# A change to a kernel

A Trainium2 kernel in Tile for eight cores. Each change is traced through the code before it is run; then its result is given, and at the end why.

## The inputs

From the reference program:

~~~python
kernel_name = 'mk_prb_d1_jaxref_r4_2d5e0e'
~~~

The reference program's inputs, by name, type and shape, before any split over the cores:

~~~text
L0_attn_x: bfloat16 [2, 2048, 512]
L0_attn_Wq: bfloat16 [16, 32, 32]
L0_attn_Wdkv: bfloat16 [16, 128, 32]
L0_attn_Wuk: bfloat16 [16, 128, 32]
L0_attn_Wuv: bfloat16 [16, 128, 32]
L0_attn_ln_g: bfloat16 [16, 128]
L0_attn_ln_b: bfloat16 [16, 128]
L0_attn_Wo_h: bfloat16 [16, 32, 32]
L0_attn_Wo: bfloat16 [512, 512]
L0_attn_bo: bfloat16 [512]
L0_ffn_gate_w: bfloat16 [512, 8]
L0_ffn_gate_b: bfloat16 [8]
L0_ffn_expert_w: bfloat16 [8, 512, 512]
L0_ffn_expert_b: bfloat16 [8, 512]
~~~

## The kernel

This version passes the check below.

~~~python
import math
import concourse.bass as bass
from concourse import mybir
F32 = mybir.dt.float32
BF = mybir.dt.bfloat16
AF = mybir.ActivationFunctionType
ALU = mybir.AluOpType
AX = mybir.AxisListType
ET = mybir.EngineType
RG = [list(range(8))]
EPS = 1e-5
def input_shard_spec():
    hd = ("core_a", "core_b")
    return {
        "L0_attn_x": ("hbm", None, None),
        "L0_attn_Wq": (hd, None, None),
        "L0_attn_Wdkv": (hd, None, None),
        "L0_attn_Wuk": (hd, None, None),
        "L0_attn_Wuv": (hd, None, None),
        "L0_attn_ln_g": (hd, None),
        "L0_attn_ln_b": (hd, None),
        "L0_attn_Wo_h": (hd, None, None),
    }
def kernel(tc, ins, outs):
    from contextlib import ExitStack
    with ExitStack() as ctx:
        _body(ctx, tc, ins, outs)
def _body(ctx, tc, ins, outs):
    nc = tc.nc
    x = ins["L0_attn_x"]
    out = outs[0]
    const = ctx.enter_context(tc.sbuf_pool(name="const", bufs=1))
    work = ctx.enter_context(tc.sbuf_pool(name="work", bufs=3))
    pp = ctx.enter_context(tc.sbuf_pool(name="pp", bufs=8))
    ps_sc = ctx.enter_context(tc.psum_pool(name="ps_sc", bufs=3))
    ps_acc = ctx.enter_context(tc.psum_pool(name="ps_acc", bufs=1))
    ps_f = ctx.enter_context(tc.psum_pool(name="ps_f", bufs=1))
    xb = [const.tile([128, 4, 512], BF, name=f"xb{c}") for c in range(4)]
    def load_xb(c, eng=None, n0=0, n1=4):
        (eng or nc.sync).dma_start(
            out=xb[c][:, n0:n1, :],
            in_=x[0, 512 * c + 128 * n0 : 512 * c + 128 * n1, :].rearrange("(n p) d -> p n d", p=128),
        )
    def wload(name, pat, shape, eng=None):
        t = const.tile(shape, BF, name=name)
        (eng or nc.sync).dma_start(out=t[:], in_=pat)
        return t
    load_xb(0, nc.sync, 0, 2)
    pid = nc.partition_id()
    bsel = pid % 2
    gsel = pid // 2
    xo_all = const.tile([128, 4, 512], BF, name="xo_all")
    nc.scalar.dma_start(
        out=xo_all[:].rearrange("p c (o d) -> p c o d", o=1),
        in_=x[0, :, :].rearrange("(c g p) d -> p c g d", c=4, p=128)[:, :, bass.ds(gsel, 1), :],
    )
    nc.scalar.preload_act_table_set("natural_log_exp_and_others")
    wd = wload("wd", ins["L0_attn_Wdkv"][:, :, :].rearrange("h l d -> l h d"), [128, 4, 32])
    g4 = wload("g4", ins["L0_attn_ln_g"][:, :], [4, 128])
    load_xb(0, nc.sync, 2, 4)
    wuk = wload("wuk", ins["L0_attn_Wuk"][:, :, :].rearrange("h l d -> l h d"), [128, 4, 32])
    wq = wload("wq", ins["L0_attn_Wq"][:, :, :].rearrange("h i j -> (h i) j"), [128, 32])
    wuv = wload("wuv", ins["L0_attn_Wuv"][:, :, :].rearrange("h l d -> l h d"), [128, 4, 32])
    woh = wload("woh", ins["L0_attn_Wo_h"][:, :, :].rearrange("h i j -> (h i) j"), [128, 32])
    b4 = wload("b4", ins["L0_attn_ln_b"][:, :], [4, 128])
    load_xb(1)
    bo = wload("bo", ins["L0_attn_bo"][:].partition_broadcast(128), [128, 512])
    gw = wload("gw", ins["L0_ffn_gate_w"][:, :].rearrange("(k p) e -> p k e", p=128), [128, 4, 8])
    gb = wload("gb", ins["L0_ffn_gate_b"][:].partition_broadcast(128), [128, 8])
    we = [None] * 8
    be = [None] * 8
    ew = ins["L0_ffn_expert_w"]
    def load_we(e):
        we[e] = wload(f"we{e}", ew[e, :, :].rearrange("(k p) o -> p k o", p=128), [128, 4, 512])
        be[e] = wload(f"be{e}", ins["L0_ffn_expert_b"][e, :].partition_broadcast(128), [128, 512])
    load_we(0)
    def bulk_loads():
        nonlocal wo
        gate = const.tile([128, 24], F32, name="bulk_gate")
        nc.sync.dma_start(out=gate[:], in_=mr[:].rearrange("p n k -> p (n k)"))
        load_we(1)
        load_we(2)
        load_xb(2)
        load_we(3)
        load_we(4)
        wo = wload("wo", ins["L0_attn_Wo"][:, :].rearrange("(n p) f -> p n f", p=128), [128, 4, 512])
        load_we(5)
        load_we(6)
        load_xb(3)
        load_we(7)
    wo = None
    ctx.enter_context(tc.manual_schedule(engines={ET.PE, ET.Activation, ET.DVE, ET.Pool, ET.SP}))
    ident = const.tile([128, 128], BF, name="ident")
    nc.gpsimd.memset(ident[:], 0.0)
    nc.gpsimd.affine_select(
        out=ident[:], in_=ident[:], compare_op=ALU.not_equal, fill=1.0, base=0,
        pattern=[[-1, 128]], channel_multiplier=1,
    )
    epst = const.tile([128, 1], F32, name="epst")
    nc.vector.memset(epst[:], EPS)
    bm = const.tile([128, 128], BF, name="bm")
    nc.vector.memset(bm[:], 0.0)
    bm4 = const.tile([128, 4], BF, name="bm4")
    nc.vector.memset(bm4[:], 0.0)
    for h in range(4):
        nc.vector.memset(bm[32 * h : 32 * h + 32, 32 * h : 32 * h + 32], 1.0)
        nc.vector.memset(bm4[32 * h : 32 * h + 32, h : h + 1], 1.0)
    ones = const.tile([128, 128], BF, name="ones")
    nc.vector.memset(ones[:], 1.0)
    cen = const.tile([128, 128], BF, name="cen")
    nc.vector.tensor_scalar(cen[:], ident[:], 1.0, -1.0 / 128, ALU.mult, ALU.add)
    xnT = const.tile([128, 2048], BF, name="xnT")
    kT = const.tile([128, 2048], BF, name="kT")
    qT = const.tile([128, 2048], BF, name="qT")
    V = const.tile([128, 16, 4, 33], BF, name="V")
    mv = const.tile([128, 4, 2], F32, name="mv")
    rr = const.tile([128, 4], F32, name="rr")
    rl = const.tile([128, 4], F32, name="rl")
    mvo = const.tile([128, 3, 2], F32, name="mvo")
    rlo = const.tile([128, 3], F32, name="rlo")
    mro = const.tile([128, 3, 2], F32, name="mro")
    mre = const.tile([128, 8, 6], F32, name="mre")
    mr = const.tile([128, 12, 2], F32, name="mr")
    xn = const.tile([128, 16, 128], BF, name="xn")
    kk = const.tile([128, 16, 4, 32], BF, name="kk")
    pr = const.tile([128, 2048], BF, name="pr")
    snd = [const.tile([128, 8, 128], BF, name=f"snd{e}") for e in range(4)]
    rcv = [const.tile([128, 8, 128], BF, name=f"rcv{e}") for e in range(4)]
    res = [const.tile([128, 512], BF, name=f"res{e}") for e in range(4)]
    evr = [const.tile([128, 8, 512], BF, name=f"evr{e}") for e in range(4)]
    def scratch():
        return ps_sc.tile([128, 2, 512], F32, name="sc", tag="sc")
    def sF():
        return ps_f.tile([128, 512], F32, name="ft", tag="ft")[:]
    def sA():
        return ps_acc.tile([128, 512], F32, name="acc", tag="acc")[:]
    def sS():
        return scratch()[:, 0, :]
    def st_stats(n):
        st = work.tile([128, 6], F32, name="st")
        nc.vector.bn_stats(st[:], xb[n // 4][:, n % 4, :])
        nc.vector.bn_aggr(mv[:, n, :], st[:])
    def st_rsq(n0, n1):
        nc.scalar.activation(rl[:, n0:n1], mv[:, n0:n1, 1], AF.Ln, bias=epst[:])
        nc.scalar.activation(rr[:, n0:n1], rl[:, n0:n1], AF.Exp, scale=-0.5)
    def so_stats(c):
        st = work.tile([128, 6], F32, name="st")
        nc.vector.bn_stats(st[:], xo_all[:, c, :])
        nc.vector.bn_aggr(mvo[:, c - 1, :], st[:])
    def so_rsq():
        nc.vector.tensor_copy(mro[:, :, 0], mvo[:, :, 0])
        nc.scalar.activation(rlo[:], mvo[:, :, 1], AF.Ln, bias=epst[:])
        nc.scalar.activation(mro[:, :, 1], rlo[:], AF.Exp, scale=-0.5)
    def so_gather():
        with tc.collective(replica_groups=RG, shared_outs=[mre[:]], sems=1) as cc:
            (sem,) = cc.sems
            inc = cc.remote_dma_broadcast_einops(
                mre[:], mro[:].rearrange("p c k -> p (c k)"), remote_sem=sem, repeat="R p f -> S p R f"
            )
            cc.wait_inc(sem, inc, acquire=[mre[:]])
    def so_pick():
        nc.vector.tensor_copy(
            mr[:].rearrange("p (c g) k -> p g c k", c=3),
            mre[:].rearrange("p (g b) (c k) -> p g b c k", b=2, c=3)[:, :, bass.ds(bsel, 1), :, :].rearrange(
                "p g b c k -> p g (b c) k"
            ),
        )
    def st_xn(n0, n1, eng=None):
        for n in range(n0, n1):
            m_, r_ = (mv[:, n, 0:1], rr[:, n : n + 1]) if n < 4 else (mr[:, n - 4, 0:1], mr[:, n - 4, 1:2])
            (eng or nc.vector).tensor_scalar(
                xn[:, n, :], xb[n // 4][:, n % 4, bass.ds(gsel * 128, 128)], m_, r_,
                ALU.subtract, ALU.mult,
            )
    def st_B(n0, n1, bank, cp=None):
        t = bank.bitcast(BF)
        for n in range(n0, n1):
            nc.tensor.transpose(t[:, 128 * (n - n0) : 128 * (n - n0) + 128], xn[:, n, :], ident[:])
        return lambda: (cp or nc.vector.tensor_copy)(xnT[:, 128 * n0 : 128 * n1], t[:, 0 : 128 * (n1 - n0)])
    def st_C1(n0, n1, bank):
        cs = slice(128 * n0, 128 * n1)
        t = bank[:, 0 : 128 * (n1 - n0)]
        nc.tensor.matmul(t, Gb[:], xnT[:, cs], start=True, stop=True)
        return lambda: nc.vector.tensor_tensor(pr[:, cs], t, xnT[:, cs], ALU.mult)
    def st_C2(n0, n1, bank, cp=None):
        cs = slice(128 * n0, 128 * n1)
        t = bank[:, 0 : 128 * (n1 - n0)]
        nc.tensor.matmul(t, Qb[:], xnT[:, cs], start=True, stop=True)
        return lambda: (cp or nc.vector.tensor_copy)(qT[:, cs], t)
    vcs = {}
    def st_D(n0, n1, bank):
        m = 4 * (n1 - n0)
        for n in range(n0, n1):
            nc.tensor.matmul(
                bank[:, 4 * (n - n0) : 4 * (n - n0) + 4], pr[:, 128 * n : 128 * n + 128], bm4[:],
                start=True, stop=True,
            )
        def post():
            vc = work.tile([128, 16], F32, name="vc")
            nc.vector.tensor_scalar(vc[:, 0:m], bank[:, 0:m], 0.0, EPS, ALU.max, ALU.add)
            vcs[n0] = vc
        return post
    rks = {}
    def st_rk(n0, n1):
        m = 4 * (n1 - n0)
        vl = work.tile([128, 16], F32, name="vl")
        rk = work.tile([128, 16], F32, name="rk")
        nc.scalar.activation(vl[:, 0:m], vcs[n0][:, 0:m], AF.Ln)
        nc.scalar.activation(rk[:, 0:m], vl[:, 0:m], AF.Exp, scale=-0.5)
        rks[n0] = rk
    def st_kk(n0, n1, eng):
        m = 4 * (n1 - n0)
        eng.tensor_tensor(
            kk[:, n0:n1, :, :].rearrange("p n h d -> p (n h) d"),
            xn[:, n0:n1, :].rearrange("p n (h d) -> p (n h) d", h=4),
            rks[n0][:, 0:m].unsqueeze(2).broadcast_to([128, m, 32]), ALU.mult,
        )
    def st_E(n0, n1, bank, cp=None):
        t = bank.bitcast(BF)
        for n in range(n0, n1):
            nc.tensor.transpose(
                t[:, 128 * (n - n0) : 128 * (n - n0) + 128],
                kk[:, n, :, :].rearrange("p h d -> p (h d)"), ident[:],
            )
        return lambda: (cp or nc.vector.tensor_copy)(kT[:, 128 * n0 : 128 * n1], t[:, 0 : 128 * (n1 - n0)])
    def st_F(n0, n1, bank, cp=None):
        m = n1 - n0
        for n in range(n0, n1):
            nc.tensor.matmul(
                bank[:, 128 * (n - n0) : 128 * (n - n0) + 128], kT[:, 128 * n : 128 * n + 128], Nb[:],
                start=True, stop=True,
            )
        return lambda: (cp or nc.vector.tensor_copy)(
            V[:, n0:n1, :, 0:32], bank[:, 0 : 128 * m].rearrange("p (n h e) -> p n h e", n=m, h=4)
        )
    def scores(u, j, sa, sb):
        for i in range(2):
            kt = 2 * j + i
            q0 = 256 * u + (128 if (j == u and i == 1) else 0)
            n = 256 * (u + 1) - q0
            for h in range(4):
                hs = slice(32 * h, 32 * h + 32)
                nc.tensor.matmul(
                    (sa, sb)[h // 2][:, h % 2, 256 * i : 256 * i + n],
                    kT[hs, 128 * kt : 128 * kt + 128], qT[hs, q0 : q0 + n],
                    start=True, stop=True, tile_position=(32 * h, 0),
                )
    def exps(u, j, sa, sb, mid=None):
        W = 512 if j < u else 384
        P = []
        for s_ in (sa, sb):
            if mid and s_ is sb:
                mid()
            t = pp.tile([128, 2, 512], BF, name="P", tag="P")
            nc.scalar.activation(t[:, :, 0:W], s_[:, :, 0:W], AF.Exp)
            P.append(t)
        if j == u:
            for t in P:
                v = t[:].rearrange("p h (i c) -> p h i c", i=2)[:, :, :, 0:128]
                nc.gpsimd.affine_select(
                    out=v, in_=v, pattern=[[0, 2], [0, 2], [1, 128]], compare_op=ALU.is_ge, fill=0.0,
                    base=0, channel_multiplier=-1,
                )
        return P
    groups = [(u, j) for u in range(8) for j in [u] + list(range(u))]
    G = len(groups)
    SA = {}
    SB = {}
    P = {}
    own = {}
    S8 = const.tile([128, 8], F32, name="S8")
    def gate_sum(bank):
        for k in range(4):
            nc.tensor.matmul(bank[:, 0:8], ones[:], gw[:, k, :], start=(k == 0), stop=(k == 3))
        return lambda: nc.vector.tensor_copy(S8[:], bank[:, 0:8])
    def own_x(c):
        xo = xo_all[:, c, :]
        acc = const.tile([128, 512], F32, name=f"facc{c}")
        nc.gpsimd.tensor_tensor(acc[:], xo, bo[:], ALU.add)
        own[c] = dict(xo=xo, acc=acc)
    def own_n(c):
        if c == 0:
            mo = const.tile([128, 2], F32, name="mo0")
            nc.vector.tensor_copy(mo[:, 0:1], mv[:, :, 0][:, bass.ds(gsel, 1)])
            nc.vector.tensor_copy(mo[:, 1:2], rr[:, bass.ds(gsel, 1)])
            mo = mo[:]
        else:
            mo = mro[:, c - 1, :]
        xno = const.tile([128, 512], BF, name=f"xno{c}")
        nc.vector.tensor_scalar(xno[:], own[c]["xo"], mo[:, 0:1], mo[:, 1:2], ALU.subtract, ALU.mult)
        own[c].update(mo=mo, xno=xno[:])
    def own_T(c, key, bank, cp=None):
        t = bank.bitcast(BF)
        for k in range(4):
            nc.tensor.transpose(t[:, 128 * k : 128 * k + 128], own[c][key][:, 128 * k : 128 * k + 128], ident[:])
        d = const.tile([128, 512], BF, name=f"{key}T{c}")
        own[c][key + "T"] = d
        return lambda: (cp or nc.vector.tensor_copy)(d[:], t[:, 0:512])
    def own_gate(c, bank):
        rT, mo = own[c]["xoT"], own[c]["mo"]
        for k in range(4):
            nc.tensor.matmul(
                bank[:, 0:8], rT[:, 128 * k : 128 * k + 128], gw[:, k, :], start=(k == 0), stop=(k == 3)
            )
        lg = work.tile([128, 8], F32, name="lg")
        own[c]["lg"] = lg
        return lambda: nc.vector.scalar_tensor_tensor(
            lg[:], S8[:], mo[:, 0:1], bank[:, 0:8], ALU.mult, ALU.subtract
        )
    def own_top2(c):
        lg, mo = own[c]["lg"], own[c]["mo"]
        nr = work.tile([128, 1], F32, name="nr")
        nc.vector.tensor_scalar(nr[:], mo[:, 1:2], -1.0, None, ALU.mult)
        lg2 = work.tile([128, 8], F32, name="lg2")
        nc.vector.scalar_tensor_tensor(lg2[:], lg[:], nr[:], gb[:], ALU.mult, ALU.add)
        m8 = work.tile([128, 8], F32, name="m8")
        nc.vector.max(m8[:], lg2[:])
        w = const.tile([128, 8], F32, name=f"w{c}")
        nc.vector.tensor_scalar(w[:], lg2[:], m8[:, 1:2], 0.5, ALU.is_ge, ALU.mult)
        own[c]["w"] = w
    ft = {}
    def ffn_mm(c, e, ks):
        if 0 in ks:
            ft[(c, e)] = sF()
        t = ft[(c, e)]
        xT = own[c]["xnoT"]
        for k in ks:
            nc.tensor.matmul(t, xT[:, 128 * k : 128 * k + 128], we[e][:, k, :], start=(k == 0), stop=(k == 3))
    def ffn_post(c, e):
        t = ft.pop((c, e))
        acc = own[c]["acc"]
        z = work.tile([128, 512], BF, name="z")
        nc.vector.tensor_tensor(z[:], t, be[e][:], ALU.add)
        y = work.tile([128, 512], BF, name="y")
        nc.vector.tensor_scalar(y[:], z[:], 0.0, own[c]["w"][:, e : e + 1], ALU.max, ALU.mult)
        nc.gpsimd.tensor_tensor(acc[:], acc[:], y[:], ALU.add)
    woT = const.tile([128, 4, 512], BF, name="woT")
    def prep_wo(k, bank):
        t = bank.bitcast(BF)
        for n in range(4):
            nc.tensor.transpose(t[:, 128 * n : 128 * n + 128], wo[:, n, 128 * k : 128 * k + 128], ident[:])
        return lambda: nc.vector.tensor_copy(woT[:, k, :], t[:, 0:512])
    def pv(u, j, P_, acc, first):
        for i in range(2):
            kt = 2 * j + i
            for h in range(4):
                for qb in range(2):
                    if j == u and i == 1:
                        if qb == 0:
                            continue
                        c0 = 256
                    else:
                        c0 = 256 * i + 128 * qb
                    nc.tensor.matmul(
                        acc[:, qb, h, :], P_[h // 2][:, h % 2, c0 : c0 + 128], V[:, kt, h, :],
                        start=(first and i == 0 and h == 0 and qb == 0), stop=(j == u - 1 or u == 0),
                        skip_group_check=True,
                    )
    fo = {}
    def finish_dve(u, acc):
        rd = work.tile([128, 8], F32, name="rd")
        av = acc.rearrange("p b h e -> p (b h) e")
        nc.vector.reciprocal(rd[:], av[:, :, 32])
        o = work.tile([128, 8, 32], BF, name="o")
        nc.vector.tensor_tensor(
            o[:], av[:, :, 0:32], rd[:].unsqueeze(2).broadcast_to([128, 8, 32]), ALU.mult
        )
        fo[u] = o
    def finish_T(u, bank):
        t = bank.bitcast(BF)
        of = fo[u][:].rearrange("p (b h) e -> p b (h e)", b=2)
        for b in range(2):
            nc.tensor.transpose(t[:, 128 * b : 128 * b + 128], of[:, b, :], ident[:])
        h = 2 * (u % 2)
        return lambda: nc.vector.tensor_scalar(
            snd[u // 2][:].rearrange("p (g b) q -> p g b q", b=2)[:, h : h + 2, bass.ds(bsel, 1), :],
            t[:, 0:256].rearrange("p (g b q) -> p g b q", g=2, b=1),
            cvT[:], None, ALU.add,
        )
    def exchange(e):
        with tc.collective(replica_groups=RG, shared_outs=[rcv[e][:]], sems=1) as cc:
            (sem,) = cc.sems
            inc = cc.remote_dma_broadcast_einops(
                rcv[e][:], snd[e][:].rearrange("p s q -> p (s q)"), remote_sem=sem,
                rearrange="R p (S q) -> S p R q",
            )
            cc.wait_inc(sem, inc, acquire=[rcv[e][:]])
    def outproj(e, bank):
        rv = rcv[e][:].rearrange("p (g b) q -> p g b q", b=2)
        for g in range(4):
            nc.tensor.matmul(
                bank, rv[:, g, bass.ds(bsel, 1), :].rearrange("p b q -> p (b q)"), woT[:, g, :],
                start=(g == 0), stop=(g == 3),
            )
        return lambda: nc.vector.tensor_tensor(res[e][:], bank, own[e]["acc"][:], ALU.add)
    def gather(e):
        with tc.collective(replica_groups=RG, shared_outs=[evr[e][:]], sems=1) as cc:
            (sem,) = cc.sems
            inc = cc.remote_dma_broadcast_einops(
                evr[e][:], res[e][:], remote_sem=sem, repeat="R p f -> S p R f"
            )
            cc.wait_inc(sem, inc, acquire=[evr[e][:]])
        for b in range(2):
            nc.sync.dma_start(
                out=out[b, 512 * e : 512 * e + 512, :].rearrange("(g q) d -> q g d", q=128),
                in_=evr[e][:].rearrange("p (g b) d -> p g b d", b=2)[:, :, b, :],
            )
    nc.gpsimd.memset(V[:, :, :, 32:33], 1.0)
    for e in range(4):
        nc.gpsimd.memset(snd[e][:], 0.0)
    st_stats(0)
    st_stats(1)
    st_rsq(0, 2)
    p = sF()
    nc.tensor.matmul(p[:, 0:128], cen[:], wd[:].rearrange("p h d -> p (h d)"), start=True, stop=True)
    wc = const.tile([128, 128], BF, name="wc")
    nc.scalar.copy(wc[:], p[:, 0:128])
    p2 = sA()
    nc.tensor.matmul(p2[:, 0:4], g4[:], ident[0:4, 0:4], start=True, stop=True)
    gbT = const.tile([128, 8], BF, name="gbT")
    nc.scalar.copy(gbT[:, 0:4], p2[:, 0:4])
    st_xn(0, 2)
    def masked(bank, lhsT, rhs, name, scale=1.0):
        nc.tensor.matmul(bank[:, 0:128], lhsT, rhs, start=True, stop=True)
        t = const.tile([128, 128], BF, name=name)
        nc.vector.scalar_tensor_tensor(t[:], bank[:, 0:128], scale, bm[:], ALU.mult, ALU.mult)
        return t
    def blk(src, name):
        t = const.tile([128, 4, 32], BF, name=name)
        nc.gpsimd.tensor_tensor(
            t[:], src[:].unsqueeze(1).broadcast_to([128, 4, 32]),
            bm[:].rearrange("p (h d) -> p h d", h=4), ALU.mult,
        )
        return t[:].rearrange("p h d -> p (h d)")
    def transp(bank, src, name):
        qb = bank.bitcast(BF)
        nc.tensor.transpose(qb[:, 0:128], src, ident[:])
        t = const.tile([128, 128], BF, name=name)
        nc.scalar.copy(t[:], qb[:, 0:128])
        return t
    wq_b = blk(wq, "wq_b")
    woh_b = blk(woh, "woh_b")
    Gb = masked(sS(), wc[:], wc[:], "Gb", 1.0 / 128)
    b = st_B(0, 2, sS(), nc.scalar.copy)
    wcg = const.tile([128, 4, 32], BF, name="wcg")
    nc.vector.tensor_tensor(
        wcg[:], wc[:].rearrange("p (h d) -> p h d", h=4),
        gbT[:, 0:4].unsqueeze(2).broadcast_to([128, 4, 32]), ALU.mult,
    )
    wcgf = wcg[:].rearrange("p h d -> p (h d)")
    b()
    st_stats(2)
    wqT = transp(sS(), wq_b, "wqT")
    T1 = masked(sA(), wuk[:].rearrange("p h d -> p (h d)"), wcgf, "T1")
    b = st_C1(0, 2, sF())
    b()
    st_stats(3)
    q = sS()
    nc.tensor.matmul(q[:, 0:128], wqT[:], T1[:], start=True, stop=True)
    Qb = const.tile([128, 128], BF, name="Qb")
    nc.scalar.mul(Qb[:], q[:, 0:128], 1.0 / math.sqrt(128.0))
    b = st_D(0, 2, sS())
    b()
    st_rk(0, 2)
    b = st_C2(0, 2, sS(), nc.scalar.copy)
    b()
    st_rsq(2, 4)
    so_stats(1)
    st_kk(0, 2, nc.vector)
    b = st_E(0, 2, sF())
    st_xn(2, 4)
    b()
    so_stats(2)
    SA[0] = scratch()
    SB[0] = scratch()
    scores(*groups[0], SA[0], SB[0])
    so_stats(3)
    def mid0():
        so_rsq()
        so_gather()
    P[0] = exps(*groups[0], SA[0], SB[0], mid0)
    b = st_B(2, 4, sA())
    b()
    T2 = masked(sF(), wuv[:].rearrange("p h d -> p (h d)"), wcgf, "T2")
    b = st_C1(2, 4, sS())
    b()
    b = st_C2(2, 4, sA())
    b()
    b = st_D(2, 4, sF())
    b()
    st_rk(2, 4)
    wohT = transp(sS(), woh_b, "wohT")
    own_x(0)
    own_n(0)
    st_kk(2, 4, nc.vector)
    b = st_E(2, 4, sA())
    b()
    so_pick()
    bulk_loads()
    st_xn(4, 8)
    q = sF()
    nc.tensor.matmul(q[:, 0:128], T2[:], wohT[:], start=True, stop=True)
    nc.tensor.matmul(q[:, 128:132], b4[:], ident[0:4, 0:4], start=True, stop=True)
    Nb = const.tile([128, 128], BF, name="Nb")
    nc.vector.tensor_copy(Nb[:], q[:, 0:128])
    nc.vector.tensor_copy(gbT[:, 4:8], q[:, 128:132])
    cvT = const.tile([128, 1], F32, name="cvT")
    bwb = const.tile([128, 1], BF, name="bwb")
    def bias_col1(bank):
        nc.tensor.matmul(bank[:, 0:4], wuv[:].rearrange("p h d -> p (h d)"), gbT[:, 4:8], start=True, stop=True)
        def post():
            bws = const.tile([128, 4], F32, name="bws")
            nc.vector.tensor_tensor(bws[:], bank[:, 0:4], bm4[:], ALU.mult)
            bw1 = const.tile([128, 1], F32, name="bw1")
            nc.vector.reduce_sum(bw1[:], bws[:], axis=AX.X)
            nc.vector.tensor_copy(bwb[:], bw1[:])
        return post
    def bias_col2(bank):
        nc.tensor.matmul(bank[:, 0:1], wohT[:], bwb[:], start=True, stop=True)
        return lambda: nc.vector.tensor_copy(cvT[:], bank[:, 0:1])
    ex = {g: [] for g in range(G + 2)}
    pre = {g: [] for g in range(G + 2)}
    dv = {g: [] for g in range(G + 2)}
    ac = {g: [] for g in range(G + 2)}
    po = {g: [] for g in range(G + 2)}
    rx = {0: [], 1: [], 2: []}
    ap_ = {g: [] for g in range(G + 2)}
    rx[0] += [lambda k: st_B(4, 8, k), lambda k: st_F(0, 4, k)]
    ex[0] += [lambda k: st_C1(4, 8, k), lambda k: st_C2(4, 8, k)]
    rx[1] += [lambda k: st_E(4, 8, k), bias_col1]
    ap_[1] += [lambda: st_rk(4, 8)]
    pre[1] += [lambda: st_kk(4, 8, nc.vector)]
    ex[1] += [lambda k: own_T(0, "xno", k), lambda k: own_T(0, "xo", k)]
    rx[2] += [bias_col2, lambda k: st_F(4, 8, k), gate_sum, lambda k: own_gate(0, k)]
    dv[2] += [lambda: own_top2(0)]
    dv[2] += [lambda: st_xn(8, 12)]
    ex[4] += [lambda k: st_B(8, 12, k)]
    ex[5] += [lambda k: st_C1(8, 12, k)]
    ex[6] += [lambda k: st_C2(8, 12, k)]
    ex[7] += [lambda k: st_D(8, 12, k)]
    ap_[8] += [lambda: st_rk(8, 12)]
    pre[8] += [lambda: st_kk(8, 12, nc.vector)]
    ex[8] += [lambda k: st_E(8, 12, k)]
    ex[9] += [lambda k: st_F(8, 12, k)]
    pre[2] += [lambda: own_x(1)]
    dv[2] += [lambda: own_n(1)]
    ex[3] += [lambda k: own_T(1, "xno", k)]
    ex[5] += [lambda k: own_T(1, "xo", k)]
    ex[6] += [lambda k: own_gate(1, k)]
    dv[6] += [lambda: own_top2(1)]
    for k_ in range(4):
        ex[(10, 11, 12, 12)[k_]] += [lambda k, k_=k_: prep_wo(k_, k)]
    dv[13] += [lambda: st_xn(12, 14)]
    dv[14] += [lambda: st_xn(14, 16)]
    ex[16] += [lambda k: st_B(12, 16, k)]
    ex[17] += [lambda k: st_C1(12, 16, k)]
    ex[18] += [lambda k: st_C2(12, 16, k), lambda k: st_D(12, 16, k)]
    ap_[19] += [lambda: st_rk(12, 16)]
    pre[19] += [lambda: st_kk(12, 16, nc.vector)]
    ex[19] += [lambda k: st_E(12, 16, k)]
    ex[20] += [lambda k: st_F(12, 16, k)]
    pre[9] += [lambda: own_x(2)]
    dv[9] += [lambda: own_n(2)]
    ex[13] += [lambda k: own_T(2, "xno", k)]
    ex[14] += [lambda k: own_T(2, "xo", k)]
    ex[15] += [lambda k: own_gate(2, k)]
    dv[15] += [lambda: own_top2(2)]
    pre[21] += [lambda: own_x(3)]
    dv[21] += [lambda: own_n(3)]
    ex[23] += [lambda k: own_T(3, "xno", k)]
    ex[24] += [lambda k: own_T(3, "xo", k)]
    ex[25] += [lambda k: own_gate(3, k)]
    dv[25] += [lambda: own_top2(3)]
    ends = {}
    for g, (u, j) in enumerate(groups):
        ends[u] = g
    for u in range(7):
        ex[ends[u] + 2] = [lambda k, u=u: finish_T(u, k)] + ex[ends[u] + 2]
        if u % 2 == 1:
            po[ends[u] + 2] += [lambda u=u: exchange(u // 2)]
    for e, s_ in ((0, 15), (1, 21), (2, 30)):
        ex[s_] += [lambda k, e=e: outproj(e, k)]
        po[s_] += [lambda e=e: gather(e)]
    F0 = 3
    blocks = [(c, e) for c in range(4) for e in range(8)]
    acc = {}
    def do_pv(g):
        u, j = groups[g]
        first = j == u
        if first:
            acc[u] = sA()[:, 0:264].rearrange("p (b h e) -> p b h e", b=2, h=4)
        pv(u, j, P.pop(g), acc[u], first)
        if g == ends[u]:
            finish_dve(u, acc[u])
    def extras(g, x_):
        assert len(ex[g]) <= 2, (g, len(ex[g]))
        posts = [f(x_[:, i, :]) for i, f in enumerate(ex[g])]
        for f in posts:
            f()
    def rounds(fs):
        for f in fs:
            f(sF())()
    SA[1] = scratch()
    for g in range(G):
        if g + 1 < G:
            SB[g + 1] = scratch()
            scores(*groups[g + 1], SA[g + 1], SB[g + 1])
            for f in ap_[g]:
                f()
            P[g + 1] = exps(*groups[g + 1], SA[g + 1], SB[g + 1])
        for f in pre[g]:
            f()
        if g < F0:
            rounds(rx[g])
        if g >= 1:
            do_pv(g - 1)
        if g + 2 < G:
            SA[g + 2] = scratch()
        if ex[g]:
            extras(g, SA[g + 2] if g + 2 < G else scratch())
        if g == 0:
            rounds([lambda k: st_D(4, 8, k)])
        blkc = blocks[g - F0] if 0 <= g - F0 < len(blocks) else None
        if blkc:
            ffn_mm(*blkc, (0, 1, 2, 3))
            ffn_post(*blkc)
        for f in dv[g] + ac[g] + po[g]:
            f()
    do_pv(G - 1)
    x_ = scratch()
    finish_T(7, x_[:, 0, :])()
    exchange(3)
    x_ = scratch()
    outproj(3, x_[:, 0, :])()
    gather(3)
~~~

## The check

Each version is built for the chip and then run in the instruction-level simulator with its race detector on. The run must end, and the outputs must be finite and agree with the reference within bounds. A version can fail by a data race, a semaphore race, a deadlock, NaN or inf, wrong values, a read of memory that it has not written, or a refusal by the build. The simulator fills memory that was never written with NaN and refuses most reads of bytes that still belong to an earlier tile. Tile gives a tile its slot at its first write; tiles of one tag take their slots in the order in which the code first writes them, while other ready work may be reordered; a deadlock over slots is found when the kernel is built.

## Change 1, to the kernel above

~~~diff
--- before.py
+++ after.py
@@ -9,6 +9,8 @@
 ET = mybir.EngineType
 RG = [list(range(8))]
 EPS = 1e-5
+NB = 15
+I32 = mybir.dt.uint32
 def input_shard_spec():
     hd = ("core_a", "core_b")
     return {
@@ -67,28 +69,18 @@
     bo = wload("bo", ins["L0_attn_bo"][:].partition_broadcast(128), [128, 512])
     gw = wload("gw", ins["L0_ffn_gate_w"][:, :].rearrange("(k p) e -> p k e", p=128), [128, 4, 8])
     gb = wload("gb", ins["L0_ffn_gate_b"][:].partition_broadcast(128), [128, 8])
-    we = [None] * 8
-    be = [None] * 8
     ew = ins["L0_ffn_expert_w"]
-    def load_we(e):
-        we[e] = wload(f"we{e}", ew[e, :, :].rearrange("(k p) o -> p k o", p=128), [128, 4, 512])
-        be[e] = wload(f"be{e}", ins["L0_ffn_expert_b"][e, :].partition_broadcast(128), [128, 512])
-    load_we(0)
+    eb_in = ins["L0_ffn_expert_b"]
+    wo = wload("wo", ins["L0_attn_Wo"][:, :].rearrange("(n p) f -> p n f", p=128), [128, 4, 512])
+    wst = ctx.enter_context(tc.sbuf_pool(name="wst", bufs=4))
+    dram = ctx.enter_context(tc.tile_pool(name="dram", bufs=1, space=bass.MemoryType.DRAM))
+    XN = dram.tile([512, 512], BF, name="XN")
+    Y = dram.tile([128 * NB, 512], BF, name="Y")
     def bulk_loads():
-        nonlocal wo
         gate = const.tile([128, 24], F32, name="bulk_gate")
         nc.sync.dma_start(out=gate[:], in_=mr[:].rearrange("p n k -> p (n k)"))
-        load_we(1)
-        load_we(2)
         load_xb(2)
-        load_we(3)
-        load_we(4)
-        wo = wload("wo", ins["L0_attn_Wo"][:, :].rearrange("(n p) f -> p n f", p=128), [128, 4, 512])
-        load_we(5)
-        load_we(6)
         load_xb(3)
-        load_we(7)
-    wo = None
     ctx.enter_context(tc.manual_schedule(engines={ET.PE, ET.Activation, ET.DVE, ET.Pool, ET.SP}))
     ident = const.tile([128, 128], BF, name="ident")
     nc.gpsimd.memset(ident[:], 0.0)
@@ -109,6 +101,29 @@
     nc.vector.memset(ones[:], 1.0)
     cen = const.tile([128, 128], BF, name="cen")
     nc.vector.tensor_scalar(cen[:], ident[:], 1.0, -1.0 / 128, ALU.mult, ALU.add)
+    rev8 = const.tile([128, 8], F32, name="rev8")
+    thr = const.tile([128, 4], F32, name="thr")
+    blkid = const.tile([128, NB], F32, name="blkid")
+    io128 = const.tile([128, 128], F32, name="io128")
+    pcol = const.tile([128, 1], F32, name="pcol")
+    ccol = const.tile([128, 8], F32, name="ccol")
+    lowe = const.tile([128, 8, 8], F32, name="lowe")
+    tri = const.tile([128, 128], BF, name="tri")
+    def routing_consts():
+        def io(t, pattern, base=0, cm=0):
+            nc.gpsimd.iota(t, pattern, base=base, channel_multiplier=cm, allow_small_or_imprecise_dtypes=True)
+        io(rev8[:], [[-1, 8]], base=8)
+        io(thr[:], [[128, 4]])
+        io(blkid[:], [[1, NB]])
+        io(io128[:], [[1, 128]])
+        io(pcol[:], [[0, 1]], cm=1)
+        io(ccol[:].rearrange("p (k c) -> p k c", k=2), [[0, 2], [1, 4]])
+        io(lowe[:], [[1, 8], [-1, 8]])
+        nc.gpsimd.tensor_scalar(lowe[:], lowe[:], 0.0, None, ALU.is_gt)
+        nc.gpsimd.affine_select(
+            out=tri[:], in_=ones[:], compare_op=ALU.is_gt, fill=0.0, base=0, pattern=[[1, 128]],
+            channel_multiplier=-1,
+        )
     xnT = const.tile([128, 2048], BF, name="xnT")
     kT = const.tile([128, 2048], BF, name="kT")
     qT = const.tile([128, 2048], BF, name="qT")
@@ -119,6 +134,7 @@
     mvo = const.tile([128, 3, 2], F32, name="mvo")
     rlo = const.tile([128, 3], F32, name="rlo")
     mro = const.tile([128, 3, 2], F32, name="mro")
+    mo4 = const.tile([128, 4, 2], F32, name="mo4")
     mre = const.tile([128, 8, 6], F32, name="mre")
     mr = const.tile([128, 12, 2], F32, name="mr")
     xn = const.tile([128, 16, 128], BF, name="xn")
@@ -127,7 +143,8 @@
     snd = [const.tile([128, 8, 128], BF, name=f"snd{e}") for e in range(4)]
     rcv = [const.tile([128, 8, 128], BF, name=f"rcv{e}") for e in range(4)]
     res = [const.tile([128, 512], BF, name=f"res{e}") for e in range(4)]
-    evr = [const.tile([128, 8, 512], BF, name=f"evr{e}") for e in range(4)]
+    evp = ctx.enter_context(tc.sbuf_pool(name="evp", bufs=2))
+    evr = {}
     def scratch():
         return ps_sc.tile([128, 2, 512], F32, name="sc", tag="sc")
     def sF():
@@ -267,73 +284,178 @@
     SA = {}
     SB = {}
     P = {}
-    own = {}
+    fbase = const.tile([128, 4, 512], F32, name="fbase")
+    xnr = const.tile([128, 4, 512], BF, name="xnr")
+    xoT = const.tile([128, 4, 512], BF, name="xoT")
     S8 = const.tile([128, 8], F32, name="S8")
-    def gate_sum(bank):
-        for k in range(4):
-            nc.tensor.matmul(bank[:, 0:8], ones[:], gw[:, k, :], start=(k == 0), stop=(k == 3))
-        return lambda: nc.vector.tensor_copy(S8[:], bank[:, 0:8])
-    def own_x(c):
-        xo = xo_all[:, c, :]
-        acc = const.tile([128, 512], F32, name=f"facc{c}")
-        nc.gpsimd.tensor_tensor(acc[:], xo, bo[:], ALU.add)
-        own[c] = dict(xo=xo, acc=acc)
-    def own_n(c):
-        if c == 0:
-            mo = const.tile([128, 2], F32, name="mo0")
-            nc.vector.tensor_copy(mo[:, 0:1], mv[:, :, 0][:, bass.ds(gsel, 1)])
-            nc.vector.tensor_copy(mo[:, 1:2], rr[:, bass.ds(gsel, 1)])
-            mo = mo[:]
-        else:
-            mo = mro[:, c - 1, :]
-        xno = const.tile([128, 512], BF, name=f"xno{c}")
-        nc.vector.tensor_scalar(xno[:], own[c]["xo"], mo[:, 0:1], mo[:, 1:2], ALU.subtract, ALU.mult)
-        own[c].update(mo=mo, xno=xno[:])
-    def own_T(c, key, bank, cp=None):
+    lg = const.tile([128, 4, 8], F32, name="lg")
+    oh = const.tile([128, 2, 4, 8], F32, name="oh")
+    Mb = const.tile([128, 4, 8], BF, name="Mb")
+    Mc = const.tile([128, 5, 8], BF, name="Mc")
+    slot = const.tile([128, 8], F32, name="slot")
+    slot_i = const.tile([128, 8], I32, name="slot_i")
+    tok_i = const.tile([128, NB], I32, name="tok_i")
+    eb_i = const.tile([128, NB], mybir.dt.int32, name="eb_i")
+    rh = const.tile([128, 8, 2, NB], BF, name="rh")
+    ohl = const.tile([128, 8, 128], BF, name="ohl")
+    def own_stats():
+        nc.vector.tensor_copy(mo4[:, 0, 0:1], mv[:, :, 0][:, bass.ds(gsel, 1)])
+        nc.vector.tensor_copy(mo4[:, 0, 1:2], rr[:, bass.ds(gsel, 1)])
+        nc.vector.tensor_copy(mo4[:, 1:4, :], mro[:])
+    def own_base(c):
+        nc.gpsimd.tensor_tensor(fbase[:, c, :], xo_all[:, c, :], bo[:], ALU.add)
+    def own_norm(c):
+        nc.vector.tensor_scalar(
+            xnr[:, c, :], xo_all[:, c, :], mo4[:, c, 0:1], mo4[:, c, 1:2], ALU.subtract, ALU.mult
+        )
+    def own_store():
+        nc.sync.dma_start(out=XN[:, :].rearrange("(c p) d -> p c d", p=128), in_=xnr[:])
+    def own_T(c, bank, cp=None):
         t = bank.bitcast(BF)
         for k in range(4):
-            nc.tensor.transpose(t[:, 128 * k : 128 * k + 128], own[c][key][:, 128 * k : 128 * k + 128], ident[:])
-        d = const.tile([128, 512], BF, name=f"{key}T{c}")
-        own[c][key + "T"] = d
-        return lambda: (cp or nc.vector.tensor_copy)(d[:], t[:, 0:512])
-    def own_gate(c, bank):
-        rT, mo = own[c]["xoT"], own[c]["mo"]
+            nc.tensor.transpose(t[:, 128 * k : 128 * k + 128], xo_all[:, c, 128 * k : 128 * k + 128], ident[:])
+        return lambda: (cp or nc.vector.tensor_copy)(xoT[:, c, :], t[:, 0:512])
+    def gate_mm(bank):
+        for k in range(4):
+            nc.tensor.matmul(bank[:, 32:40], ones[:], gw[:, k, :], start=(k == 0), stop=(k == 3))
+        for c in range(4):
+            for k in range(4):
+                nc.tensor.matmul(
+                    bank[:, 8 * c : 8 * c + 8], xoT[:, c, 128 * k : 128 * k + 128], gw[:, k, :],
+                    start=(k == 0), stop=(k == 3),
+                )
+        def post():
+            tt = nc.vector.tensor_tensor
+            mu = mo4[:, :, 0:1].broadcast_to([128, 4, 8])
+            nc.vector.tensor_copy(S8[:], bank[:, 32:40])
+            t0 = work.tile([128, 4, 8], F32, name="rt0")
+            tt(t0[:], S8[:].unsqueeze(1).broadcast_to([128, 4, 8]), mu, ALU.mult)
+            tt(lg[:], bank[:, 0:32].rearrange("p (c e) -> p c e", c=4), t0[:], ALU.subtract)
+        return post
+    def bcl(ap, n):
+        return ap.unsqueeze(2).broadcast_to([ap.shape[0], ap.shape[1], n])
+    rev_b = rev8[:].unsqueeze(1).broadcast_to([128, 4, 8])
+    def route_top(k):
+        tt = nc.vector.tensor_tensor
+        if k == 0:
+            tt(lg[:], lg[:], mo4[:, :, 1:2].broadcast_to([128, 4, 8]), ALU.mult)
+            tt(lg[:], lg[:], gb[:].unsqueeze(1).broadcast_to([128, 4, 8]), ALU.add)
+        else:
+            nc.vector.scalar_tensor_tensor(lg[:], oh[:, 0], -1e30, lg[:], ALU.mult, ALU.add)
+        m = work.tile([128, 4], F32, name="rm")
+        nc.vector.reduce_max(m[:], lg[:], axis=AX.X)
+        q = work.tile([128, 4, 8], F32, name="rq")
+        tt(q[:], lg[:], bcl(m[:], 8), ALU.is_equal)
+        tt(q[:], q[:], rev_b, ALU.mult)
+        i_ = work.tile([128, 4], F32, name="ri")
+        nc.vector.reduce_max(i_[:], q[:], axis=AX.X)
+        tt(oh[:, k], rev_b, bcl(i_[:], 8), ALU.is_equal)
+        if k == 1:
+            tt(Mb[:], oh[:, 0], oh[:, 1], ALU.add)
+            nc.vector.memset(Mc[:, 0, :], 0.0)
+            for c in range(4):
+                tt(Mc[:, c + 1, :], Mc[:, c, :], Mb[:, c, :], ALU.add)
+    def rank_mm(bank):
+        R = bank[:, 0:32]
+        nc.tensor.matmul(R, tri[:], Mb[:].rearrange("p c e -> p (c e)"), start=True, stop=False)
+        nc.tensor.matmul(R, ones[:], Mc[:, 0:4, :].rearrange("p c e -> p (c e)"), start=False, stop=True)
+        nc.tensor.matmul(bank[:, 32:40], ones[:], Mc[:, 4, :], start=True, stop=True)
+        def post():
+            tt = nc.vector.tensor_tensor
+            q = work.tile([128, 8, 4], F32, name="rc")
+            tt(q[:], bcl(bank[:, 32:40], 4), thr[:].unsqueeze(1).broadcast_to([128, 8, 4]), ALU.is_gt)
+            nb = work.tile([128, 8], F32, name="rnb")
+            nc.vector.reduce_sum(nb[:], q[:], axis=AX.X)
+            up = work.tile([128, 8, 8], F32, name="rup")
+            tt(up[:], lowe[:], nb[:].unsqueeze(1).broadcast_to([128, 8, 8]), ALU.mult)
+            cx = work.tile([128, 8], F32, name="rcx")
+            nc.vector.reduce_sum(cx[:], up[:], axis=AX.X)
+            sf = work.tile([128, 4, 8], F32, name="rsf")
+            nc.vector.scalar_tensor_tensor(
+                sf[:], cx[:].unsqueeze(1).broadcast_to([128, 4, 8]), 128.0, R.rearrange("p (c e) -> p c e", c=4),
+                ALU.mult, ALU.add,
+            )
+            for k in range(2):
+                t = work.tile([128, 4, 8], F32, name="rst")
+                tt(t[:], oh[:, k], sf[:], ALU.mult)
+                nc.vector.reduce_sum(slot[:, 4 * k : 4 * k + 4], t[:], axis=AX.X)
+            tt(nb[:], nb[:], cx[:], ALU.add)
+            eq = work.tile([128, NB, 8], F32, name="req")
+            tt(eq[:], bcl(blkid[:], 8), nb[:].unsqueeze(1).broadcast_to([128, NB, 8]), ALU.is_ge)
+            ebf = work.tile([128, NB], F32, name="rebf")
+            nc.vector.reduce_sum(ebf[:], eq[:], axis=AX.X)
+            nc.vector.tensor_scalar(eb_i[:], ebf[:], 7.0, None, ALU.min)
+            nc.vector.tensor_copy(slot_i[:], slot[:])
+        return post
+    def route_inv():
+        tt = nc.vector.tensor_tensor
+        hi_i = work.tile([128, 8], I32, name="rhi")
+        nc.vector.tensor_scalar(hi_i[:], slot_i[:], 7, None, ALU.logical_shift_right)
+        hi = work.tile([128, 8], F32, name="rhf")
+        nc.vector.tensor_copy(hi[:], hi_i[:])
+        lo = work.tile([128, 8], F32, name="rlo_")
+        nc.vector.scalar_tensor_tensor(lo[:], hi[:], -128.0, slot[:], ALU.mult, ALU.add)
+        tt(ohl[:], bcl(lo[:], 128), io128[:].unsqueeze(1).broadcast_to([128, 8, 128]), ALU.is_equal)
+        oq = work.tile([128, 8, NB], F32, name="roq")
+        tt(oq[:], bcl(hi[:], NB), blkid[:].unsqueeze(1).broadcast_to([128, 8, NB]), ALU.is_equal)
+        nc.vector.tensor_scalar(rh[:, :, 0, :], oq[:], pcol[:], None, ALU.mult)
+        tt(rh[:, :, 1, :], oq[:], bcl(ccol[:], NB), ALU.mult)
+    def inv_mm(bank):
+        for k in range(8):
+            nc.tensor.matmul(
+                bank[:, 0 : 2 * NB], ohl[:, k, :], rh[:, k, :, :].rearrange("p a b -> p (a b)"),
+                start=(k == 0), stop=(k == 7),
+            )
+        def post():
+            t1 = work.tile([128, NB], F32, name="rt1")
+            nc.vector.tensor_copy(t1[:], bank[:, 0:NB])
+            nc.vector.scalar_tensor_tensor(tok_i[:], bank[:, NB : 2 * NB], 128.0, t1[:], ALU.mult, ALU.add)
+        return post
+    we, be, xg, xgT, ft = {}, {}, {}, {}, {}
+    def blk_load(i):
+        e_ = nc.sync.value_load(eb_i[0:1, i : i + 1], min_val=0, max_val=7)
+        we[i] = wst.tile([128, 4, 512], BF, name="we", tag="we")
+        nc.sync.dma_start(
+            out=we[i][:].rearrange("p (x k) o -> p x k o", x=1),
+            in_=ew[bass.ds(e_, 1), :, :].rearrange("e (k p) o -> p e k o", p=128),
+        )
+        be[i] = wst.tile([128, 512], BF, name="be", tag="be")
+        nc.sync.dma_start(
+            out=be[i][:], in_=eb_in[bass.ds(e_, 1), :].rearrange("e o -> (e o)").partition_broadcast(128)
+        )
+    def blk_gather(i):
+        xg[i] = wst.tile([128, 512], BF, name="xg", tag="xg")
+        nc.gpsimd.indirect_dma_start(
+            xg[i][:], None, XN[:, :], bass.IndirectOffsetOnAxis(ap=tok_i[:, i : i + 1], axis=0)
+        )
+    def blk_T(i, bank):
+        t = bank.bitcast(BF)
+        for k in range(4):
+            nc.tensor.transpose(t[:, 128 * k : 128 * k + 128], xg[i][:, 128 * k : 128 * k + 128], ident[:])
+        xgT[i] = wst.tile([128, 512], BF, name="xgT", tag="xgT")
+        return lambda: nc.vector.tensor_copy(xgT[i][:], t[:, 0:512])
+    def blk_mm(i):
+        ft[i] = sF()
         for k in range(4):
             nc.tensor.matmul(
-                bank[:, 0:8], rT[:, 128 * k : 128 * k + 128], gw[:, k, :], start=(k == 0), stop=(k == 3)
-            )
-        lg = work.tile([128, 8], F32, name="lg")
-        own[c]["lg"] = lg
-        return lambda: nc.vector.scalar_tensor_tensor(
-            lg[:], S8[:], mo[:, 0:1], bank[:, 0:8], ALU.mult, ALU.subtract
-        )
-    def own_top2(c):
-        lg, mo = own[c]["lg"], own[c]["mo"]
-        nr = work.tile([128, 1], F32, name="nr")
-        nc.vector.tensor_scalar(nr[:], mo[:, 1:2], -1.0, None, ALU.mult)
-        lg2 = work.tile([128, 8], F32, name="lg2")
-        nc.vector.scalar_tensor_tensor(lg2[:], lg[:], nr[:], gb[:], ALU.mult, ALU.add)
-        m8 = work.tile([128, 8], F32, name="m8")
-        nc.vector.max(m8[:], lg2[:])
-        w = const.tile([128, 8], F32, name=f"w{c}")
-        nc.vector.tensor_scalar(w[:], lg2[:], m8[:, 1:2], 0.5, ALU.is_ge, ALU.mult)
-        own[c]["w"] = w
-    ft = {}
-    def ffn_mm(c, e, ks):
-        if 0 in ks:
-            ft[(c, e)] = sF()
-        t = ft[(c, e)]
-        xT = own[c]["xnoT"]
-        for k in ks:
-            nc.tensor.matmul(t, xT[:, 128 * k : 128 * k + 128], we[e][:, k, :], start=(k == 0), stop=(k == 3))
-    def ffn_post(c, e):
-        t = ft.pop((c, e))
-        acc = own[c]["acc"]
+                ft[i], xgT[i][:, 128 * k : 128 * k + 128], we[i][:, k, :], start=(k == 0), stop=(k == 3)
+            )
+    def blk_post(i):
         z = work.tile([128, 512], BF, name="z")
-        nc.vector.tensor_tensor(z[:], t, be[e][:], ALU.add)
+        nc.vector.tensor_tensor(z[:], ft.pop(i), be[i][:], ALU.add)
         y = work.tile([128, 512], BF, name="y")
-        nc.vector.tensor_scalar(y[:], z[:], 0.0, own[c]["w"][:, e : e + 1], ALU.max, ALU.mult)
-        nc.gpsimd.tensor_tensor(acc[:], acc[:], y[:], ALU.add)
+        nc.vector.tensor_scalar(y[:], z[:], 0.0, None, ALU.max)
+        nc.sync.dma_start(out=Y[128 * i : 128 * i + 128, :], in_=y[:])
+    yg = const.tile([128, 8, 512], BF, name="yg")
+    def comb_gather(c):
+        for k in range(2):
+            nc.gpsimd.indirect_dma_start(
+                yg[:, 4 * k + c, :], None, Y[:, :], bass.IndirectOffsetOnAxis(ap=slot_i[:, 4 * k + c : 4 * k + c + 1], axis=0)
+            )
+    def comb_add(c):
+        t = work.tile([128, 512], F32, name="ysum")
+        nc.vector.tensor_tensor(t[:], yg[:, c, :], yg[:, 4 + c, :], ALU.add)
+        nc.vector.scalar_tensor_tensor(fbase[:, c, :], t[:], 0.5, fbase[:, c, :], ALU.mult, ALU.add)
     woT = const.tile([128, 4, 512], BF, name="woT")
     def prep_wo(k, bank):
         t = bank.bitcast(BF)
@@ -392,8 +514,9 @@
                 bank, rv[:, g, bass.ds(bsel, 1), :].rearrange("p b q -> p (b q)"), woT[:, g, :],
                 start=(g == 0), stop=(g == 3),
             )
-        return lambda: nc.vector.tensor_tensor(res[e][:], bank, own[e]["acc"][:], ALU.add)
+        return lambda: nc.vector.tensor_tensor(res[e][:], bank, fbase[:, e, :], ALU.add)
     def gather(e):
+        evr[e] = evp.tile([128, 8, 512], BF, name="evr", tag="evr")
         with tc.collective(replica_groups=RG, shared_outs=[evr[e][:]], sems=1) as cc:
             (sem,) = cc.sems
             inc = cc.remote_dma_broadcast_einops(
@@ -490,8 +613,7 @@
     b()
     st_rk(2, 4)
     wohT = transp(sS(), woh_b, "wohT")
-    own_x(0)
-    own_n(0)
+    own_stats()
     st_kk(2, 4, nc.vector)
     b = st_E(2, 4, sA())
     b()
@@ -523,54 +645,54 @@
     dv = {g: [] for g in range(G + 2)}
     ac = {g: [] for g in range(G + 2)}
     po = {g: [] for g in range(G + 2)}
-    rx = {0: [], 1: [], 2: []}
+    rx = {g: [] for g in range(G)}
     ap_ = {g: [] for g in range(G + 2)}
     rx[0] += [lambda k: st_B(4, 8, k), lambda k: st_F(0, 4, k)]
+    pre[0] += [routing_consts]
     ex[0] += [lambda k: st_C1(4, 8, k), lambda k: st_C2(4, 8, k)]
     rx[1] += [lambda k: st_E(4, 8, k), bias_col1]
     ap_[1] += [lambda: st_rk(4, 8)]
     pre[1] += [lambda: st_kk(4, 8, nc.vector)]
-    ex[1] += [lambda k: own_T(0, "xno", k), lambda k: own_T(0, "xo", k)]
-    rx[2] += [bias_col2, lambda k: st_F(4, 8, k), gate_sum, lambda k: own_gate(0, k)]
-    dv[2] += [lambda: own_top2(0)]
-    dv[2] += [lambda: st_xn(8, 12)]
-    ex[4] += [lambda k: st_B(8, 12, k)]
-    ex[5] += [lambda k: st_C1(8, 12, k)]
-    ex[6] += [lambda k: st_C2(8, 12, k)]
+    ex[1] += [lambda k: own_T(0, k), lambda k: own_T(1, k)]
+    ex[2] += [lambda k: own_T(2, k)]
+    rx[2] += [bias_col2, lambda k: st_F(4, 8, k), lambda k: own_T(3, k)]
+    rx[3] += [gate_mm]
+    dv[2] += [lambda: own_norm(0), lambda: own_norm(1), lambda: own_norm(2), lambda: own_norm(3), own_store]
+    dv[3] += [lambda: route_top(0), lambda: route_top(1)]
+    ex[4] += [rank_mm]
+    dv[4] += [route_inv, lambda: st_xn(8, 12)]
+    rx[5] += [inv_mm]
+    ex[5] += [lambda k: st_B(8, 12, k)]
+    ex[6] += [lambda k: st_C1(8, 12, k), lambda k: st_C2(8, 12, k)]
     ex[7] += [lambda k: st_D(8, 12, k)]
     ap_[8] += [lambda: st_rk(8, 12)]
     pre[8] += [lambda: st_kk(8, 12, nc.vector)]
     ex[8] += [lambda k: st_E(8, 12, k)]
     ex[9] += [lambda k: st_F(8, 12, k)]
-    pre[2] += [lambda: own_x(1)]
-    dv[2] += [lambda: own_n(1)]
-    ex[3] += [lambda k: own_T(1, "xno", k)]
-    ex[5] += [lambda k: own_T(1, "xo", k)]
-    ex[6] += [lambda k: own_gate(1, k)]
-    dv[6] += [lambda: own_top2(1)]
     for k_ in range(4):
-        ex[(10, 11, 12, 12)[k_]] += [lambda k, k_=k_: prep_wo(k_, k)]
-    dv[13] += [lambda: st_xn(12, 14)]
-    dv[14] += [lambda: st_xn(14, 16)]
-    ex[16] += [lambda k: st_B(12, 16, k)]
-    ex[17] += [lambda k: st_C1(12, 16, k)]
-    ex[18] += [lambda k: st_C2(12, 16, k), lambda k: st_D(12, 16, k)]
+        ex[(3, 26, 27, 27)[k_]] += [lambda k, k_=k_: prep_wo(k_, k)]
+    dv[12] += [lambda: st_xn(12, 14)]
+    dv[13] += [lambda: st_xn(14, 16)]
+    ex[14] += [lambda k: st_B(12, 16, k)]
+    ex[15] += [lambda k: st_C1(12, 16, k)]
+    ex[17] += [lambda k: st_C2(12, 16, k)]
+    ex[18] += [lambda k: st_D(12, 16, k)]
     ap_[19] += [lambda: st_rk(12, 16)]
     pre[19] += [lambda: st_kk(12, 16, nc.vector)]
     ex[19] += [lambda k: st_E(12, 16, k)]
     ex[20] += [lambda k: st_F(12, 16, k)]
-    pre[9] += [lambda: own_x(2)]
-    dv[9] += [lambda: own_n(2)]
-    ex[13] += [lambda k: own_T(2, "xno", k)]
-    ex[14] += [lambda k: own_T(2, "xo", k)]
-    ex[15] += [lambda k: own_gate(2, k)]
-    dv[15] += [lambda: own_top2(2)]
-    pre[21] += [lambda: own_x(3)]
-    dv[21] += [lambda: own_n(3)]
-    ex[23] += [lambda k: own_T(3, "xno", k)]
-    ex[24] += [lambda k: own_T(3, "xo", k)]
-    ex[25] += [lambda k: own_gate(3, k)]
-    dv[25] += [lambda: own_top2(3)]
+    for c in range(4):
+        pre[10 + c] += [lambda c=c: own_base(c)]
+    fblk = {11 + i: i for i in range(NB)}
+    for g, i in fblk.items():
+        po[g - 4] += [lambda i=i: blk_load(i), lambda i=i: blk_gather(i)]
+        ex[g - 1] += [lambda k, i=i: blk_T(i, k)]
+    po[26] += [lambda: comb_gather(0), lambda: comb_gather(1)]
+    po[27] += [lambda: comb_gather(2), lambda: comb_gather(3)]
+    dv[28] += [lambda: comb_add(0)]
+    dv[29] += [lambda: comb_add(1)]
+    dv[30] += [lambda: comb_add(2)]
+    dv[31] += [lambda: comb_add(3)]
     ends = {}
     for g, (u, j) in enumerate(groups):
         ends[u] = g
@@ -578,11 +700,9 @@
         ex[ends[u] + 2] = [lambda k, u=u: finish_T(u, k)] + ex[ends[u] + 2]
         if u % 2 == 1:
             po[ends[u] + 2] += [lambda u=u: exchange(u // 2)]
-    for e, s_ in ((0, 15), (1, 21), (2, 30)):
+    for e, s_ in ((0, 29), (1, 31), (2, 33)):
         ex[s_] += [lambda k, e=e: outproj(e, k)]
         po[s_] += [lambda e=e: gather(e)]
-    F0 = 3
-    blocks = [(c, e) for c in range(4) for e in range(8)]
     acc = {}
     def do_pv(g):
         u, j = groups[g]
@@ -593,7 +713,7 @@
         if g == ends[u]:
             finish_dve(u, acc[u])
     def extras(g, x_):
-        assert len(ex[g]) <= 2, (g, len(ex[g]))
+        assert len(ex[g]) <= 2 or g + 2 >= G, (g, len(ex[g]))
         posts = [f(x_[:, i, :]) for i, f in enumerate(ex[g])]
         for f in posts:
             f()
@@ -610,8 +730,7 @@
             P[g + 1] = exps(*groups[g + 1], SA[g + 1], SB[g + 1])
         for f in pre[g]:
             f()
-        if g < F0:
-            rounds(rx[g])
+        rounds(rx[g])
         if g >= 1:
             do_pv(g - 1)
         if g + 2 < G:
@@ -620,10 +739,9 @@
             extras(g, SA[g + 2] if g + 2 < G else scratch())
         if g == 0:
             rounds([lambda k: st_D(4, 8, k)])
-        blkc = blocks[g - F0] if 0 <= g - F0 < len(blocks) else None
-        if blkc:
-            ffn_mm(*blkc, (0, 1, 2, 3))
-            ffn_post(*blkc)
+        if g in fblk:
+            blk_mm(fblk[g])
+            blk_post(fblk[g])
         for f in dv[g] + ac[g] + po[g]:
             f()
     do_pv(G - 1)
~~~

### Trace

1. The diff in order.
 - Constants: `NB = 15`, and `I32`, which is really uint32.
 - Loads: eight resident `we`/`be` pairs go; `wo` loads early; pool `wst` (4 slots per tag) and DRAM tiles `XN` [512,512] and `Y` [1920,512] arrive.
 - `routing_consts`: seven iotas, a compare and an affine_select on Pool.
 - `mo4`; `evr` moves to `evp` with 2 slots.
 - Dense own-token FFN replaced by routing (`gate_mm`, `route_top`, `rank_mm`, `route_inv`, `inv_mm`), block load, gather, matmul and store, then the combine.
 - `outproj` reads `fbase`; the tables `ex`, `rx`, `dv`, `po` and `pre` are rewritten; `rounds` runs at every g.

2. Is 15 blocks enough? 512 own tokens times 2 give 1024 assignments over 8 experts. The sum of ceilings is at most 8 + floor((1024-8)/128) = 15. One expert holds at most 512 assignments, and `thr` = 0,128,256,384 with is_gt counts ceil(n/128) up to 4. Closed.

3. Table sizes. G = 36 and ends are 0,2,5,9,14,20,27,35, so finish_T sits at 2,4,7,11,16,22,29. `blk_T` fills ex[10..24]. Counts: ex[2]=2, ex[4]=2 (finish, rank), ex[6]=2, ex[7]=2, ex[11]=2, ex[14..20]=2 each, ex[22]=2, ex[27]=2, ex[29]=2 (finish, outproj 0). None exceeds the assert. PSUM is still 3*2+1+1 = 8 banks.

4. Attention stages moved. Group (4,4) is g=10 and its scores are issued at g=9. `st_E(8,12)` is at ex[8], `st_C2` at ex[6], and `st_F` at ex[9] precedes do_pv(10) at g=11. `st_D` at ex[7] precedes `st_rk` at ap_[8]. For tiles 12..15, xn is at dv[12] and dv[13], B 14, C1 15, C2 17, D 18, rk and E 19, F 20. Scores of g=21 are issued at g=20. All producers come first.

5. Gate. `own_T` for 0 and 1 is at ex[1], for 3 at rx[2], for 2 at ex[2]; `gate_mm` is at rx[3]. `own_stats` reads `mv`, `rr` and `mro`, written by st_rsq(2,4) and by `mid0` earlier. The logit is (x·gw − mu·S8)·r + gb, algebraically the old expression. Each DVE op has one PSUM input, as the Trainium skill's PSUM page demands.

6. Does a `start=True` inside a shared bank lose a sum? The skill's PSUM page says such a matmul clears bits and not data. In `gate_mm` every k-chain ends before the next starts. In `rank_mm` the tri matmul starts R and the ones matmul adds to it at once; only then does `bank[:, 32:40]` start. Completed data stays.

7. Top two. `rev8` = 8..1. q = equal·rev, its maximum names the lowest tied index, and `oh` is one-hot. For k=1 the chosen logit becomes −1e30, which is finite. Mb is 0/1 and Mc at most 4, exact in BF.

8. Rank. `tri[p,j]` keeps 1 where j−p > 0, so R[j] counts p<j, and Mc[0:4] adds earlier chunks. `lowe[i,j]` is i−j > 0, so cx is the exclusive block prefix. sf = 128·cx + R. For expert 0 with 130 tokens nb=2, and expert 1 starts at slot 256. `nb+cx` is the inclusive end, and counting ends ≤ b gives the expert of block b. Unused blocks give 8, clamped to 7. Slots reach at most 1919.

9. Inverse. hi = slot>>7 on a uint32 operand with an integer immediate; the skill's scalar-operand page has logical shifts exact in raw-bit mode. lo = slot − 128·hi. `ohl` and `rh` are fully written. Values p ≤ 127 and c ≤ 3 are exact in BF, so the 8-matmul sum is token p and token c per slot, and zero for an empty slot. tok = 128c+p matches `XN` laid out as `(c p) d`. Empty slots read row 0, which is written. `routing_consts` runs at pre[0], before the uses at dv[3] and later.

10. XN order. `own_store` follows the four `own_norm` calls at dv[2]; the first gather is po[7]. The queues differ (SP and Pool), and the skill's DMA page gives no order without a completion wait. Both go through the Tile tile `XN`, whose whole range the gather names, so the dependency is recorded. The same holds for `Y`: block 14 is stored at g=25, the first `comb_gather` is at po[26], and it names all 1920 rows, all written by 15 stores of 128.

11. Slots in `wst`. Block i loads at po[7+i], transposes at ex[10+i], and multiplies at g=11+i. Does load 4 at po[11] wait for something behind it? It needs `we[0]` and `be[0]` free; `blk_mm(0)` and `blk_post(0)` stand before po at g=11. SP at g=11 issues the Y store of block 0, then load 4. That store waits on DVE work whose inputs were loaded at po[7]. Middle trip i=7: load at 14, use at 18, and load 11 at 18 after use. Last: load 14 at 21, use at 25. `xg` is freed by ex[10+i], earlier still. No cycle.

12. The `ft` bank. `inv_mm` at rx[5] allocates and evacuates within `rounds`. At g ≥ 11 only `blk_mm` uses it, followed by `blk_post`. No cycle.

13. Dynamic load. `value_load` reads `eb_i[0:1, i:i+1]`, int32 in SBUF, written at ex[4]. The destination view [p,1,k,o] matches the source `p e k o` with e of size 1. The bias row is broadcast across 128 partitions. Values lie in 0..7. Register allocation for 15 loads is unseen builder work; each value is used only in its own two DMAs.

14. Combine. `own_base` is at pre[10..13]; comb_add(0..3) at dv[28..31]. outproj(0) at ex[29] follows dv[28]; outproj(1) at 31 follows dv[29]; outproj(2) at 33 follows dv[30]; outproj(3) is at the end. `prep_wo` is at 3, 26 and 27, before 29. 0.5·(relu1+relu2) equals the old weights of 0.5.

15. `evr` rotation: can a peer write gather(2) data into the slot while this core's output DMAs read `evr[0]`? Gather(0) is at po[29], gather(2) at po[33]; gather(3) reuses the slot of `evr[1]`. The destination is declared in `shared_outs`, and a Tile collective carries ready signals that peers wait for. If the ready signal follows the slot's release, it waits for the out-DMAs already queued on SP. Those need nothing from gather(2), so no deadlock. The signal's lines are not printed; this is the residual risk.

16. Space. Out go about 32 (evr) + 40 (we, be) + 8 + 12 KiB. In come 28 (wst) + 16 + 8 + 8 + 8 (yg) + 2 (ohl) + 6 (ysum) + a few KiB. The total shrinks.

17. Pool. Iotas, F32 compare and adds stay in SBUF; no new Pool operand is in PSUM. Indirect DMA is issued from gpsimd, which the skill's DMA page assigns to it.

18. Weighing: no certain fault was found. The riskiest new access is the remote write into a reused `evr` slot, closed by `shared_outs=[evr[e][:]]` with its ready signal. Next is the dynamic `ew[bass.ds(e_, 1), :, :]`, closed by the 0..7 clamp. The forecast is a pass.

Verdict before the run: it passes the check (chance of passing: 77 in 100).

### Result

The version passed the check.

## Why change 1 passed

A near version read memory that it had not written, or went out of bounds:

~~~text
concourse.bass_interp.WorkerFailure: Worker process crashed during simulation: 1 (exit code 1), 2 (exit code 1), 3 (exit code 1), 4 (exit code 1), 6 (exit code 1), 7 (exit code 1), 8 (exit code 1)
Worker 1 raised RuntimeError: Attempt to read data for sbuf tensor xoT_224 (id: 66) accessed memory that's uninitialized
(The other workers' errors are in this exception's `raised`, and on stderr.)
~~~

From that version to this one:

~~~diff
--- before.py
+++ after.py
@@ -656,7 +656,8 @@
     ex[1] += [lambda k: own_T(0, k), lambda k: own_T(1, k)]
     ex[2] += [lambda k: own_T(2, k)]
-    rx[2] += [bias_col2, lambda k: st_F(4, 8, k), lambda k: own_T(3, k), gate_mm]
-    dv[2] += [lambda: route_top(0), lambda: own_norm(0), lambda: own_norm(1)]
-    dv[3] += [lambda: route_top(1), lambda: own_norm(2), lambda: own_norm(3), own_store]
+    rx[2] += [bias_col2, lambda k: st_F(4, 8, k), lambda k: own_T(3, k)]
+    rx[3] += [gate_mm]
+    dv[2] += [lambda: own_norm(0), lambda: own_norm(1), lambda: own_norm(2), lambda: own_norm(3), own_store]
+    dv[3] += [lambda: route_top(0), lambda: route_top(1)]
     ex[4] += [rank_mm]
     dv[4] += [route_inv, lambda: st_xn(8, 12)]
~~~

The order that could most easily break is `gate_mm` against the four `own_T` copies. `gate_mm` reads `xoT[:, c, ...]` for c = 0 to 3. In each trip of the main loop, `rounds(rx[g])` runs before `extras(g, ...)`. Chunks 0 and 1 are written at `ex[1]`, chunk 3 at `rx[2]`, and chunk 2 only by `ex[2] += [lambda k: own_T(2, k)]`.

The near version put `gate_mm` last in `rx[2]`. It was therefore issued before the extras of g=2, and chunk 2 of `xoT` had no writer yet. That is the message: `xoT_224` "accessed memory that's uninitialized". The message names the tensor, not the chunk; the code leaves only chunk 2.

Here `rx[3] += [gate_mm]` puts the read one trip later, after all four copies. `route_top(0)` moves from `dv[2]` to `dv[3]` with it, still after `gate_mm`, and `rank_mm` at `ex[4]` follows both. The rule comes from the code and the message: PE, DVE and the other listed engines run under `manual_schedule`, and a read traced before its write gets no wait on that write.

On a chip. No chip run of this version is shown, and a pass in the simulator leaves that open.

The trace in hindsight. The forecast was right. Step 5 decided it: it lists `own_T` "for 2 at ex[2]; `gate_mm` is at rx[3]", though it does not say that rx runs before ex within a trip. Step 18 ranks other accesses as riskiest.

Step 5 names the writers incompletely: `st_rsq(2, 4)` writes only columns 2 and 3 of `rr`, while `mv` comes from `st_stats` and the other two columns of `rr` from `st_rsq(0, 2)`, all of them traced before `own_stats`.

Step 15 rests on ready-signal lines that are not printed and step 13 on unseen register allocation. The pass settles the first for the simulator only; the second is builder work, and the build went through. Step 16 is an estimate; the build found space.

To carry over. When work moves between per-trip lists of a software pipeline, order the lists within one trip as the loop body runs them, and check that every chunk a read covers was written in an earlier list or trip, or before the read in the same list as the loop body runs it.
